# A change to a kernel

A Trainium2 kernel in raw Bass. Each change is traced through the code before it is run; then its result is given, and at the end why.

## The inputs

From the reference program:

~~~python
kernel_name = 'mk_xattn_ffn_d2_seqx_r8_659a2a'
~~~

The reference program's inputs, by name, type and shape:

~~~text
x: float32 [16, 56, 256]
ctx_2048: float32 [16, 1500, 256]
L0_xattn_Wq: float32 [256, 256]
L0_xattn_bq: float32 [256]
L0_xattn_Wkv: float32 [256, 512]
L0_xattn_bkv: float32 [512]
L0_xattn_Wp: float32 [256, 256]
L0_xattn_bp: float32 [256]
L0_ffn_gate_w: float32 [256, 32]
L0_ffn_wg: float32 [32, 256, 96]
L0_ffn_wu: float32 [32, 256, 96]
L0_ffn_wd: float32 [32, 96, 256]
L0_ffn_sg: float32 [256, 192]
L0_ffn_su: float32 [256, 192]
L0_ffn_sd: float32 [192, 256]
L1_xattn_decay: float32 []
L1_xattn_W_in: float32 [256, 256]
L1_xattn_b_in: float32 [256]
L1_xattn_W_out: float32 [256, 256]
L1_xattn_b_out: float32 [256]
L1_xattn_gamma: float32 [256]
L1_xattn_beta: float32 [256]
L1_ffn_router_w: float32 [8, 256]
L1_ffn_w1: float32 [8, 352, 256]
L1_ffn_w2: float32 [8, 256, 176]
~~~

## The kernel

This version passes the check below. Parts that the changes do not touch are left out, as marked.

~~~python
import math
from contextlib import ExitStack
import concourse.bass as bass
from concourse import mybir
BATCH, SEQ, DIM = 16, 56, 256
TOK = BATCH * SEQ
LCTX = 1500
NKEY = BATCH * LCTX
HEADS, HDIM = 16, 16
P = 128
NC = DIM // P
TT = 2 * SEQ
NTT = TOK // TT
HALF = TOK // 2
TPH = HALF // TT
KT = 125
GEN = 4
# ... lines 18 to 20 left out
CT = 24
CK = CT * KT
NCH = NKEY // CK
QB = P
NQB = TOK // QB
# ... lines 26 to 30 left out
SROWS = 6
# ... lines 32 to 41 left out
WGROUP = 6
BANK = 512
ROUND = 12582912.0
HALFWORD = 8388608.0 + 25600.0
# ... lines 46 to 50 left out
def build(nc, t):
# ... lines 52 to 56 left out
    def semaphore(name):
        return stages[-1].enter_context(nc.semaphore(name))
# ... lines 59 to 64 left out
    def two(name):
        return [semaphore(f"{name}{u}") for u in range(2)]
# ... lines 67 to 73 left out
    def dve_done(ins):
        ins.then_inc(dve_wrote, 1)
        dve.wait_ge(dve_wrote, 1).then_inc(dve_wrote, -1)
# ... lines 77 to 128 left out
    class LayerNorm:
# ... lines 130 to 135 left out
        def on_dve(self):
# ... lines 137 to 142 left out
            dve.tensor_scalar(self.std[:, :], self.mv[:, :, 1], EPS, None, ALU.add).then_inc(self.var_ready, 1)
# ... lines 144 to 168 left out
    def queries():
# ... lines 170 to 176 left out
        scale = sbuf(st, "q_scale_sb", [TT, NTT * HEADS])
# ... lines 178 to 183 left out
        h_ready, h_turned, hT_ready, q_ready = (
            semaphore(n) for n in ("hq_ready", "hq_turned", "hTq_ready", "q_ready"))
# ... lines 186 to 216 left out
        def dve_program():
# ... lines 218 to 238 left out
            def part(i):
# ... lines 240 to 270 left out
    def keys_and_values():
# ... lines 272 to 299 left out
        def part(i, u):
# ... lines 301 to 313 left out
        def sp_program():
            def load_ctx(n, u):
                sp.dma_start(cx[u][:, :, :], ctxT[:, :, bass.ds(n * GK, GK)]).then_inc(cx_ld[u], 16)
            def step(n, g, s, load, more, before):
# ... lines 318 to 321 left out
                if u == 1:
                    sp.wait_ge(v_ready, 1).then_inc(v_ready, -1)
                    sp.dma_start(v_raw[:, bass.ds(g, 1), :, :].rearrange("h o p n -> p h (o n)"),
                                 kv[s // 2][:, HEADS:, :, :].rearrange("p h t d -> p h (t d)")).then_inc(v_out[s // 2], 16)
# ... lines 326 to 334 left out
        def pe_program():
            def project(u):
                pe.wait_ge(cx_ld[u], 16).then_inc(cx_ld[u], -16)
                for i in range(GEN):
                    pe.wait_ge(kv_bank_free, 1).then_inc(kv_bank_free, -1)
                    for c in range(NC):
                        last = pe.matmul(psk[:, i, :], cx[u][:, c, i * KT:(i + 1) * KT], wkv[:, c, :],
                                         start=(c == 0), stop=(c == NC - 1))
                    last.then_inc(kv_ready, 1)
            def turn(u):
# ... lines 345 to 351 left out
            def step(n, g, s, load, more, before):
# ... lines 353 to 355 left out
                if before:
                    turn(1 - u)
# ... lines 358 to 360 left out
            turn(1)
            pe.wait_ge(kv_bank_free, GEN).then_inc(kv_bank_free, -GEN)
            pe.wait_ge(rows_free, 1).then_inc(rows_free, -1)
        def dve_program():
            def step(n, g, s, load, more, before):
                u, b, lo = s % 2, s // 2, s % 2 * GEN
                if u == 0:
                    dve.wait_ge(v_out[b], 16).then_inc(v_out[b], -16)
                for i in range(GEN):
                    dve.wait_ge(kv_ready, 1).then_inc(kv_ready, -1)
                    last = dve.tensor_tensor(kv[b][:, :, lo + i, :], psk[:, i, :].rearrange("p (g d) -> p g d", d=HDIM),
                                             bkv[:, :].rearrange("p (g d) -> p g d", d=HDIM), ALU.add)
# ... lines 373 to 379 left out
                kg = kv[b][:, 0:HEADS, lo:lo + GEN, :].rearrange("p h t d -> p t h d")
                vg = kv[b][:, HEADS:, lo:lo + GEN, :].rearrange("p h t d -> p h d t")
# ... lines 382 to 385 left out
                dve.tensor_scalar(of_step(k_scale, n), by_tile, 1.0 / QMAX, TINY, ALU.mult, ALU.max)
                dve_done(dve.tensor_tensor(v_amax[:, :], v_amax[:, :], v_top[:, :], ALU.max))
                inv = k_inv[:, bass.ds(n * GEN, GEN), :]
                dve_done(dve.reciprocal(inv, of_step(k_scale, n)))
                k4 = scaled[u][:, :].rearrange("p (t h d) -> p t h d", t=GEN, d=HDIM)
                dve_done(dve.tensor_tensor(k4, kg, per_head(inv), ALU.mult))
                dve.wait_ge(parts_free, 1).then_inc(parts_free, -1)
                dve.tensor_scalar(parts[u][:, :, 0:DIM], scaled[u][:, :].rearrange("p (t n) -> p t n", t=GEN),
                                  ROUND, ROUND, ALU.add, ALU.subtract).then_inc(kr_ready, 1)
# ... lines 395 to 399 left out
        def pool_program():
            def step(n, g, s, load, more, before):
# ... lines 402 to 404 left out
                pool.tensor_tensor(q4, ints(u), per_head(of_step(k_scale, n)), ALU.mult).then_inc(kq_ready, 1)
                pool.wait_ge(high_ready, 1).then_inc(high_ready, -1)
                pool.tensor_tensor(r4, q4, part(0, u), ALU.subtract).then_inc(rest_ready, 1)
                pool.wait_ge(mid_ready, 1).then_inc(mid_ready, -1)
                pool.tensor_tensor(part(2, u), r4, part(1, u), ALU.subtract).then_inc(low_ready, 1)
            over_steps(pool, step)
        def act_program():
            def store_rows(n, u):
# ... lines 413 to 420 left out
                act.dma_start(k_rows.rearrange("(b p) n -> p b n", p=P)[:, :, bass.ds(n * GK, GK)],
                              rows[u][:, :, :]).then_inc(rows_out[u], 16)
            def step(n, g, s, load, more, before):
                u = s % 2
                act.wait_ge(kq_ready, 1).then_inc(kq_ready, -1)
                act.activation(part(0, u), by_head(kq[u]), ACT.Copy).then_inc(high_ready, 1)
                act.wait_ge(rest_ready, 1).then_inc(rest_ready, -1)
                act.activation(part(1, u), by_head(rest[u]), ACT.Copy).then_inc(mid_ready, 1)
# ... lines 429 to 447 left out
    LAST = (HEADS - 1) % (P // HDIM) * HDIM
    SPREAD = {(NCH - 2, 4): (0, 0), (NCH - 2, 12): (0, 1), (NCH - 1, 4): (1, 0), (NCH - 1, 12): (1, 1)}
    SLOTS = 8
    LAG = 5
    QUART = HALF // 2
    UNITS = NQB * NPIECE
    SCORES = NCH * UNITS
    EARLY = (1, 0, 1, 0, 1, 1, 0, 1, 1, 1, 1, 1)
    STEPS = NCH * CT
# ... lines 457 to 462 stand in the diff
        st = ExitStack()
        k1 = [sbuf(st, f"k1_{u}", [ROWS1 + MROWS, CK + P - KT], bf16) for u in range(2)]
        k2 = [sbuf(st, f"k2_{u}", [MROWS, CK + P - KT], bf16) for u in range(2)]
# ... lines 466 to 468 left out
        vt = [sbuf(st, f"vt{u}", [KT, CT, HDIM], f16) for u in range(2)]
# ... lines 470 to 473 left out
        e = [sbuf(st, f"e{i}", [P, 2, HALF]) for i in range(SLOTS)]
        r = [sbuf(st, f"r{i}", [KT, 2, HALF]) for i in range(SLOTS)]
        zeros = sbuf(st, "zeros", [KT, HALF], bf16)
        sq = sbuf(st, "sq", [QB, NQB, HEADS])
        unit_max = sbuf(st, "unit_max", [QB, NQB, NCH * NPIECE])
# ... lines 479 to 481 left out
        z = sbuf(st, "attn_z_sb", [HEADS - 1, 4, HALF])
# ... lines 483 to 486 left out
        head_sel = sbuf(st, "head_sel", [HEADS, DIM])
# ... lines 488 to 492 left out
        TB = HEADS * NKEY // KT // P
        t_parts = sbuf(s1st, "t_parts", [KT, PARTS, HEADS, NKEY // KT], bf16)
        t_rows_sb = sbuf(s1st, "t_rows_sb", [P, PARTS, TB, KT], bf16)
        s1st.close()
        keep = sbuf(st, "keep", [P, LCTX])
        ones_c = raw[:, :, :].rearrange("p a n -> p (a n)")[:, 0:LCTX]
        weight = sbuf(st, "weight", [P, LCTX])
        wsum = sbuf(st, "wsum", [P, 1])
        cb = [sbuf(st, f"cb{u}", [P, NC, LCTX]) for u in range(2)]
        prod = weight
        csum = sbuf(st, "csum", [P, NC])
        ctx_sum = sbuf(st, "ctx_sum", [P, NC, BATCH])
        w_in = sbuf(st, "w_in", [P, NC, DIM])
        w_out = sbuf(st, "w_out", [P, NC, DIM])
        b_in = sbuf(st, "b_in", [P, NC])
        b_out = sbuf(st, "b_out", [BATCH, DIM])
        mean = sbuf(st, "mean_state", [P, NC, BATCH])
# ... lines 510 to 512 left out
        psav = psum(st, "ps_av", [P, BANK])
        last_banks = (ps2[0], ps1[3], ps2[1], ps2[2])
        ps_t = [x[:, :].bitcast(bf16).rearrange("p (i k) -> p i k", k=P) for x in ps2]
        vr_ld, vr_free, v_all_ready, v_inv_ready, less_ready = (
            semaphore(n) for n in ("vr_ld", "vr_free", "v_all_ready", "v_inv_ready", "less_ready"))
        vt_ready, vs_ready, zt_ready = semaphore("vt_ready"), semaphore("vs_ready"), semaphore("zt_ready")
        t_ready, t_turned, t_copied, t_stored = (
            semaphore(n) for n in ("t_ready", "t_turned", "t_copied", "t_stored"))
        k1_ld, k1_free, k2_ld, k2_free, sk_ld, v_free, q1_ld, q1_free, q2_ld, q2_free, cb_ld, cb_free = (
            two(n) for n in ("k1_ld", "k1_free", "k2_ld", "k2_free", "sk_ld", "v_free",
                             "q1_ld", "q1_free", "q2_ld", "q2_free", "cb_ld", "cb_free"))
        e_wrote = semaphore("e_wrote")
        s2_ready, s1_ready, s1_free = (semaphore(n) for n in ("s2_ready", "s1_ready", "s1_free"))
        pair_ready = semaphore("pair_ready")
        z_landed, raw_landed, raw_free, wp_landed, wp_last_landed, bp_landed = (
            semaphore(n) for n in ("z_landed", "raw_landed", "raw_free", "wp_landed", "wp_last_landed", "bp_landed"))
        z_ready, z_spread, scales_turned, wp_ready, wp_scaled, heads_ready = (
# ... lines 530 to 536 stand in the diff
            semaphore(n) for n in ("sums_done", "av_ready", "av_kept", "av_stored"))
        bias_landed, w_landed, sq_landed = semaphore("bias_landed"), semaphore("w_landed"), semaphore("sq_landed")
        b_in_ready, x_sum_ready, mean_ready, proj_ready, summary_ready = (
            semaphore(n) for n in ("b_in_ready", "x_sum_ready", "mean_ready", "proj_ready", "summary_ready"))
        class Turn:
            def __init__(self):
                self.used, self.banks = 0, 4
            def next(self):
                self.used += 1
                return ps1[self.used % self.banks]
        def pieces(step, second, more):
# ... lines 548 to 552 left out
            lo = sum(EARLY[:step - MAIN])
            return [(True, n) for n in range(lo, lo + EARLY[step - MAIN])] if more else []
        def value_steps(j, second, more):
            few = [i for i in range(SLOTS + 7, CT) if len(pieces(j * CT + i, second, more)) < 2]
            return (few[0], few[-1]) if len(few) > 1 else (SLOTS + 7, CT - 2)
        def score_bank(i, g, both):
            return last_banks[(2 * i + g) % 4] if both else ps2[(2 * i + g) % 3]
        def over_chunks(chunk):
            for j in range(NCH):
                chunk(j, j % 2, j == 0, j == NCH - 1)
        def over_heads(head):
            head(0, None, None, 0, True)
            head(1, 0, None, 1, True)
            for h in range(2, HEADS):
                head(h, h - 1, h - 2, h % 2, h < HEADS - 1)
            head(None, HEADS - 1, HEADS - 2, 0, False)
        def sp_program():
            def load_queries(h, y):
                sp.wait_ge(q1_free[y], 1).then_inc(q1_free[y], -1)
                for i in range(PARTS):
                    lo = ROWS1 + i * HDIM
                    sp.dma_start(q1[y][lo:lo + HDIM, :], q_rows[bass.ds(h * QROWS, HDIM), :]).then_inc(q1_ld[y], 16)
            def load_scaled_queries(h, y):
                sp.wait_ge(q2_free[y], 1).then_inc(q2_free[y], -1)
                sp.dma_start(q2[y][SROWS:MROWS, :], q_rows[bass.ds(h * QROWS + HDIM, HROWS), :])\
                  .then_inc(q2_ld[y], 16)
            def load_first(h, j, u):
                sp.wait_ge(k1_free[u], 1).then_inc(k1_free[u], -1)
                sp.dma_start(k1[u][ROWS1:ROWS1 + HROWS, 0:CK],
                             k_rows[bass.ds(h * HROWS + DIM, HROWS), bass.ds(j * CK, CK)]).then_inc(k1_ld[u], 16)
            def load_second(h, j, u):
                sp.wait_ge(k2_free[u], 1).then_inc(k2_free[u], -1)
                for i in range(PARTS):
                    lo = SROWS + i * HDIM
                    sp.dma_start(k2[u][lo:lo + HDIM, 0:CK],
                                 k_rows[bass.ds(h * HDIM, HDIM), bass.ds(j * CK, CK)]).then_inc(k2_ld[u], 16)
                sp.dma_start(k2[u][0:SROWS, 0:CK],
                             t_rows[:, bass.ds(h * (NKEY // KT) + j * CT, CT), :].rearrange("r t k -> r (t k)"))\
                  .then_inc(k2_ld[u], 16)
                sp.dma_start(sk[u][:, :], k_scale[:, bass.ds(h, 1), bass.ds(j * CT, CT)]
                             .rearrange("p o t -> p (o t)")).then_inc(sk_ld[u], 16)
            def load_pair(h, j, u):
                sp.wait_ge(k1_free[u], 1).then_inc(k1_free[u], -1)
                for i in range(PARTS):
                    lo = ROWS1 + SROWS + i * HDIM
                    sp.dma_start(k1[u][lo:lo + HDIM, 0:CK],
                                 k_rows[bass.ds(h * HDIM, HDIM), bass.ds(j * CK, CK)]).then_inc(k1_ld[u], 16)
                sp.dma_start(k1[u][ROWS1:ROWS1 + SROWS, 0:CK],
                             t_rows[:, bass.ds(h * (NKEY // KT) + j * CT, CT), :].rearrange("r t k -> r (t k)"))\
                  .then_inc(k1_ld[u], 16)
            def load_paired_queries(h, y):
                sp.wait_ge(q1_free[y], 1).then_inc(q1_free[y], -1)
                sp.dma_start(q1[y][ROWS1 + SROWS:ROWS1 + MROWS, :], q_rows[bass.ds(h * QROWS + HDIM, HROWS), :])\
                  .then_inc(q1_ld[y], 16)
            def load_values(h, j):
                groups = CT // VGEN
                sp.wait_ge(vr_free, 1).then_inc(vr_free, -1)
                sp.dma_start(vr[:, :, :].rearrange("p (g t) d -> p g (t d)", t=VGEN),
                             v_raw[bass.ds(h, 1), bass.ds(j * groups, groups), :, :].rearrange("h g p n -> p (h g) n"))\
                  .then_inc(vr_ld, 16)
            def load_context(b, u):
                sp.wait_ge(cb_free[u], 1).then_inc(cb_free[u], -1)
                sp.dma_start(cb[u][:, :, :], ctxT[:, :, bass.ds(b * LCTX, LCTX)]).then_inc(cb_ld[u], 16)
            def load_summary_weights():
                with nc.allow_non_contiguous_dma(reason="a bias as columns, once"):
                    sp.dma_start(b_in[:, :], t["L1_xattn_b_in"].rearrange("(c p) -> p c", p=P)).then_inc(bias_landed, 16)
                sp.dma_start(b_out[:, :], bcast(t["L1_xattn_b_out"], BATCH)).then_inc(bias_landed, 16)
# ... lines 620 to 626 left out
            def load_kept_sums():
                sp.wait_ge(av_stored, 128)
                sp.dma_start(z[:, :, :], attn_z[:, 0:HEADS - 1, :].rearrange("g h n -> h g n")).then_inc(z_landed, 16)
# ... lines 630 to 632 left out
            def store_sums(h):
                sp.wait_ge(av_kept, 1).then_inc(av_kept, -1)
                for c in range(4):
                    sp.dma_start(attn_sums[c // 2, c % 2, bass.ds(h * HDIM, HDIM), :],
                                 av[c * QUAD:c * QUAD + HDIM, :]).then_inc(av_stored, 16)
                    sp.dma_start(attn_z[c, bass.ds(h, 1), :], av[c * QUAD + HDIM:c * QUAD + WIDE, :])\
                      .then_inc(av_stored, 16)
            def head(h1, h2, finished, y, more):
                def chunk(j, u, head_start, last):
                    if h1 is not None:
                        load_first(h1, j, u)
                        if head_start:
                            load_queries(h1, y)
                    if h2 is not None:
                        load_values(h2, j)
                        load_second(h2, j, u)
                    if h1 is None:
                        if head_start:
                            load_paired_queries(h2, y)
                        load_pair(h2, j, u)
                    if h1 is not None and j == 1:
                        load_scaled_queries(h1, y)
                    if finished is not None and j == 2:
                        store_sums(finished)
                    if h1 is None and j == 4:
                        load_kept_sums()
                    if h1 is None:
                        load_context(j * 2, 0)
                        load_context(j * 2 + 1, 1)
                        if head_start:
                            load_summary_weights()
                if h2 is not None and finished is None:
                    sp.wait_ge(t_stored, 16 * SROWS).then_inc(t_stored, -16 * SROWS)
                over_chunks(chunk)
# ... lines 667 to 672 left out
            for g in range(2):
                sp.dma_start(wp_last[g * QUAD:g * QUAD + HDIM, :], wp[LAST:P, NC - 1, :]).then_inc(wp_last_landed, 16)
            for u in range(2):
                sp.wait_ge(q1_free[u], 1).then_inc(q1_free[u], -1)
                sp.wait_ge(q2_free[u], 1).then_inc(q2_free[u], -1)
                sp.wait_ge(k1_free[u], 1).then_inc(k1_free[u], -1)
                sp.wait_ge(k2_free[u], 1).then_inc(k2_free[u], -1)
# ... lines 680 to 689 stand in the diff
                        pe.sem_inc(q2_free[y], 1)
            def score(i, g, u, y):
                pe.matmul(score_bank(i, g, False)[:, 0:HALF], k2[u][:, i * KT:i * KT + P],
# ... lines 693 to 699 stand in the diff
                        pe.sem_inc(q1_free[y], 1)
            def score_pair(i, u, y):
                rows = slice(ROWS1, ROWS1 + MROWS)
                pe.matmul(score_bank(i, 0, True)[:, 0:HALF], k2[u][:, i * KT:i * KT + P], q2[1 - y][:, 0:HALF],
# ... lines 704 to 706 left out
            def piece(n, y):
                j, at, b = n // UNITS, n % UNITS // NQB, n % NQB
                u = j % 2
                ps = turn.next()
                rows = slice(ROWS1, ROWS1 + HROWS)
                if n == 0:
                    pe.wait_ge(q1_ld[y], 48).then_inc(q1_ld[y], -48)
                if n % UNITS == 0:
                    pe.wait_ge(k1_ld[u], 16).then_inc(k1_ld[u], -16)
# ... lines 716 to 735 stand in the diff
                        last = pe.matmul(psav[c:c + WIDE, lo:hi], zt[u][0:ONES_ROW + 1, i + s, :],
                                         e[(i + s) % SLOTS][0:ONES_ROW + 1, g, lo:hi],
                                         start=False, stop=False, skip_group_check=True, tile_position=(0, c))
                if head_end:
                    pe_done(last)
                    pe.sem_inc(e_free, 2)
                    pe.sem_inc(sums_done, 1)
                elif part == 1:
                    last.then_inc(e_free, 2)
# ... lines 745 to 747 left out
            def clear_sums():
                for g in range(4):
                    pe.matmul(psav[g * QUAD:(g + 1) * QUAD, 0:HALF], zeros[:, 0:QUAD], zeros[:, :],
                              start=True, stop=True, tile_position=(0, g * QUAD))
            def shift_rows(places):
                pe.wait_ge(shift_ready, 1).then_inc(shift_ready, -1)
                for lo in (0, 4):
                    ps = turn.next()
                    pe.wait_ge(s1_free, 1).then_inc(s1_free, -1)
                    for at in places:
                        for b in range(lo, min(lo + 4, NQB)):
                            last = pe.matmul(ps[at:at + SROWS, (b - lo) * QB:(b - lo + 1) * QB], shift_parts[:, b, :],
                                             ident_b[:, :], start=True, stop=True, tile_position=(0, at))
                    last.then_inc(shift_turned, 1)
            def turn_t_rows(n):
# ... lines 763 to 766 left out
                for i in range(8):
                    part, b = divmod(n * 8 + i, TB)
                    flat = t_parts[:, part, :, :].rearrange("p h t -> p (h t)")
                    last = pe.transpose(ps_t[n % 3][:, i, 0:KT], flat[:, b::TB], ident_b[0:KT, 0:KT])
                last.then_inc(t_turned, 1)
            def sum_values(u, half):
                pe.wait_ge(vt_ready, 1).then_inc(vt_ready, -1)
                flat = vt[u][:, :, :].rearrange("p t d -> p (t d)")
                ps = turn.next()
# ... lines 776 to 778 left out
            def turn_scales():
                ps = turn.next()
                pe.wait_ge(s1_free, 1).then_inc(s1_free, -1)
                for c in range(NC):
                    last = pe.matmul(ps[:, c:c + 1], v_scale[0:1, c * P:(c + 1) * P], one[:, :], start=True, stop=True)
                last.then_inc(scales_turned, 1)
            def spread_z(c, g):
                rows = P if c == 0 else LAST
                ps = turn.next()
                if (c, g) == (0, 0):
                    pe.wait_ge(z_ready, 1).then_inc(z_ready, -1)
                pe.wait_ge(s1_free, 1).then_inc(s1_free, -1)
                pe.matmul(ps[0:rows, 0:HALF], head_sel[0:HEADS - 1, c * P:c * P + rows], z[:, g, :],
                          start=True, stop=True).then_inc(z_spread, 1)
            def project(tiles):
                for i in tiles:
# ... lines 795 to 797 left out
                    for c in range(NC):
# ... lines 799 to 801 left out
            def project_last():
                pe.wait_ge(fold_ready, 1).then_inc(fold_ready, -1)
                pe.wait_ge(av_ready, 1).then_inc(av_ready, -1)
                for weights, ps, ready in ((fold_z, ps2[0], z_folded), (fold, ps2[1], av_folded)):
                    for g in range(2):
                        last = pe.matmul(ps[g * QUAD:g * QUAD + HDIM, 0:HALF], weights[:, g, :], av[:, :],
# ... lines 808 to 819 left out
            def head(h1, h2, finished, y, more):
                first, second = h1 is not None, h2 is not None
                def step_sums(i, u, head_start):
                    at = i - LAG - (1 - i % 2)
                    if not second:
                        return
                    if head_start and i == LAG:
                        if finished is not None:
# ... lines 828 to 836 stand in the diff
                        pe.wait_ge(q2_ld[1 - y], 16).then_inc(q2_ld[1 - y], -16)
                        pe.wait_ge(q2_ready, 1).then_inc(q2_ready, -1)
                    if second:
                        pe.wait_ge(k2_ld[u], 64).then_inc(k2_ld[u], -64)
                    if not first:
                        pe.wait_ge(k1_ld[u], 64).then_inc(k1_ld[u], -64)
                    for i in range(CT) if not first else ():
                        if i < 2 and head_start:
                            for w, g in (((CT - 2, 1),), ((CT - 1, 0), (CT - 1, 1)))[i]:
                                exponentials(w, g, 1 - u, y, True)
# ... lines 847 to 850 left out
                        if (j, i) == (NCH - 2, 0):
# ... lines 852 to 854 left out
                        step_sums(i, u, head_start)
                        if i in summed:
                            sum_values(1 - u, summed.index(i))
                    for i in range(CT) if first else ():
# ... lines 859 to 861 left out
                        for g in range(2):
                            if second:
                                w = i - 1 - (g == 0)
                                if w >= 0:
                                    exponentials(w, 1 - g, u, 1 - y, last)
                                elif not head_start:
                                    exponentials(w + CT, 1 - g, 1 - u, 1 - y, False)
                                elif finished is not None:
                                    exponentials(w + CT, 1 - g, 1 - u, y, True)
                                score(i, g, u, 1 - y)
                            if g == 0:
                                step_sums(i, u, head_start)
                                if i in summed:
                                    sum_values(1 - u, summed.index(i))
# ... lines 876 to 883 left out
                if not first:
                    pe.wait_ge(s1_free, 4).then_inc(s1_free, -1)
                    turn.banks = 3
                    pe.wait_ge(q1_ld[y], 16).then_inc(q1_ld[y], -16)
                over_chunks(chunk)
# ... lines 889 to 892 left out
            def last_exponentials(i):
                for g in range(2):
                    paired_exponentials(i, g, 1, 0, True)
            pe.wait_ge(w_landed, 32).then_inc(w_landed, -32)
            pe.wait_ge(b_in_ready, 1).then_inc(b_in_ready, -1)
            pe.wait_ge(s1_free, 3).then_inc(s1_free, -3)
            for m in range(NC):
                for c in range(NC):
                    last = pe.matmul(ps1[0][:, m * BATCH:(m + 1) * BATCH], w_in[:, c, m * P:(m + 1) * P], ctx_sum[:, c, :],
# ... lines 902 to 922 stand in the diff
                if i == 0:
                    act.wait_ge(sk_ld[u], 16).then_inc(sk_ld[u], -16)
                if i % 2 == 0:
                    act.wait_ge(e_free, 2).then_inc(e_free, -2)
                    if v_used and i == SLOTS - 2:
                        act.sem_inc(v_free[1 - u], 1)
                for g in range(2):
                    ready = pair_ready if both and g == 1 else s2_ready
                    act.wait_ge(ready, 1).then_inc(ready, -1)
                    act.activation(e[i % SLOTS][0:KT, g, :], score_bank(i, g, both)[0:KT, 0:HALF], ACT.Exp,
                                   scale=sk[u][:, i:i + 1]).then_inc(e_wrote, 1)
            def copy_t_rows(n):
                act.wait_ge(t_turned, 1).then_inc(t_turned, -1)
                part, b = divmod(n * 8, TB)
                act.activation(t_rows_sb[:, part, b:b + 8, :], ps_t[n % 3][:, :, 0:KT], ACT.Copy).then_inc(t_wrote, 1)
                act.wait_ge(t_wrote, 1).then_inc(t_wrote, -1)
                act.sem_inc(t_copied, 1)
                if b == TB - 8:
                    for r in ((0, 1, 2), (3, 4), (5,))[part]:
                        act.dma_start(t_rows[r].rearrange("(q b) k -> q b k", b=TB), t_rows_sb[:, part, :, :])\
                           .then_inc(t_stored, 16)
            def copy_sums():
                act.wait_ge(sums_done, 1).then_inc(sums_done, -1)
                act.wait_ge(av_stored, 128).then_inc(av_stored, -128)
                act.activation(av[:, :], psav[:, 0:HALF], ACT.Copy).then_inc(av_ready, 1)
            def head(h1, h2, finished, y, more):
                def chunk(j, u, head_start, last):
                    if h2 is None:
                        return
                    for i in range(CT):
                        scores(i, u, not head_start or finished is not None, h1 is None)
                        if head_start and finished is not None and i == LAG - 2:
                            copy_sums()
# ... lines 956 to 958 left out
                over_chunks(chunk)
# ... lines 960 to 964 left out
            act.wait_ge(e_free, SLOTS).then_inc(e_free, -SLOTS)
            act.wait_ge(v_free[0], 1).then_inc(v_free[0], -1)
        def dve_program():
            turn = Turn()
            def piece(n, y):
                j, at, b = n // UNITS, n % UNITS // NQB, n % NQB
                ps = turn.next()
                dve.wait_ge(s1_ready, 1).then_inc(s1_ready, -1)
                top = dve.tensor_reduce(unit_max[:, b, j * NPIECE + at:j * NPIECE + at + 1], ps[:, 0:SB], axis=AX.X,
# ... lines 974 to 982 left out
            def head_max(h1):
                dve_done(dve.tensor_reduce(run_max[:, :], unit_max[:, :, :], axis=AX.X, op=ALU.max))
                dve_done(dve.tensor_tensor(shift[:, :], run_max[:, :],
                                           sq[:, :, bass.ds(h1, 1)].rearrange("p b o -> p (b o)"), ALU.mult))
                dve_done(dve.tensor_scalar(shift[:, :], shift[:, :], -1.0, LOG255, ALU.mult, ALU.add))
# ... lines 988 to 995 left out
            def shift_rows(y, pair):
                for lo, hi in ((0, BANK), (BANK, TOK)):
                    ps = turn.next()
                    dve.wait_ge(shift_turned, 1).then_inc(shift_turned, -1)
                    if pair:
                        rows = slice(ROWS1, ROWS1 + SROWS)
                        dve_done(dve.tensor_copy(q1[1 - y][rows, lo:hi], ps[rows, 0:hi - lo]))
                    copied = dve.tensor_copy(q2[y][0:SROWS, lo:hi], ps[0:SROWS, 0:hi - lo])
                    copied.then_inc(s1_free, 1) if lo == 0 else dve_done(copied)
                dve.sem_inc(s1_free, 1)
                dve.sem_inc(q2_ready, 1)
            def value_sums(u, half):
                ps = turn.next()
# ... lines 1009 to 1017 left out
            def value_scales():
                dve.wait_ge(v_all_ready, 1).then_inc(v_all_ready, -1)
                dve_done(dve.tensor_scalar(v_scale[:, :], v_all[:, :], 1.0 / QMAX, TINY, ALU.mult, ALU.max))
                dve.reciprocal(v_inv[:, :], v_scale[:, :]).then_inc(v_inv_ready, 1)
            def weights():
                dve_done(dve.memset(ones_c[:, :], 1.0))
                dve.wait_ge(decay_ready, 1).then_inc(decay_ready, -1)
                dve_done(dve.tensor_scalar(keep[:, :], ones_c[:, :], decay[:, 0:1], None, ALU.mult))
# ... lines 1026 to 1046 stand in the diff
                dve.wait_ge(scales_turned, 1).then_inc(scales_turned, -1)
                for c in range(NC):
                    last = dve.tensor_tensor(wp[:, c, :], wp[:, c, :], ps[:, c:c + 1].to_broadcast([P, DIM]), ALU.mult)
                dve_done(last)
                dve.sem_inc(s1_free, 1)
                dve.sem_inc(wp_ready, 1)
                dve.sem_inc(wp_scaled, 1)
            def add_steps(c):
                rows = P if c == 0 else LAST
                dve.wait_ge(raw_landed, 64).then_inc(raw_landed, -64)
                dve_done(dve.tensor_tensor(raw[0:rows, 0:2, :], raw[0:rows, 0:2, :], raw[0:rows, 2:4, :], ALU.add))
            def normalise(c, g):
                rows = P if c == 0 else LAST
                ps = turn.next()
                dve.wait_ge(z_spread, 1).then_inc(z_spread, -1)
                dve_done(dve.tensor_tensor(hT[0:rows, c, g * HALF:(g + 1) * HALF], raw[0:rows, g, :], ps[0:rows, 0:HALF],
                                           ALU.mult))
                dve.sem_inc(s1_free, 1)
                if (c, g) == (0, 1):
                    dve.sem_inc(raw_free, 1)
            def add_bias():
                dve.wait_ge(bp_landed, 16).then_inc(bp_landed, -16)
# ... lines 1069 to 1076 stand in the diff
                    add_steps(j - (NCH - 2))
                if (j, i) in SPREAD:
# ... lines 1079 to 1084 stand in the diff
                dve_done(dve.reciprocal(attn_last[:, :], ps2[0][0:QUAD + HDIM, 0:HALF]))
                dve.wait_ge(av_folded, 1).then_inc(av_folded, -1)
                dve.tensor_tensor(attn_last[:, :], attn_last[:, :], ps2[1][0:QUAD + HDIM, 0:HALF], ALU.mult)\
                   .then_inc(last_ready, 1)
            def head(h1, h2, finished, y, more):
# ... lines 1090 to 1104 stand in the diff
                            head_max(h1)
                        if first and step == MAIN + 1:
                            high_part()
                        if first and step == MAIN + 3:
                            other_parts()
                        for ahead, n in todo[:-1]:
                            piece(n, 1 - y if ahead else y)
                        if i in summed:
                            value_sums(1 - u, summed.index(i))
                        for ahead, n in todo[-1:]:
                            piece(n, 1 - y if ahead else y)
                        if first and step == MAIN + TURNED:
                            shift_rows(y, not more)
                        if not second and last and i == 0:
                            value_scales()
                over_chunks(chunk)
            for u in range(2):
                dve.sem_inc(k1_free[u], 1)
                dve.sem_inc(k2_free[u], 1)
                dve.sem_inc(q1_free[u], 1)
                dve.sem_inc(q2_free[u], 1)
# ... lines 1126 to 1132 stand in the diff
                dve.tensor_tensor(fold[:, g, :], ident[:, lo:lo + HDIM], ident[:, lo + 2 * QUAD:lo + 2 * QUAD + HDIM], ALU.add)
                lo += HDIM
                last = dve.tensor_tensor(fold_z[:, g, :], ident[:, lo:lo + 1].to_broadcast([P, HDIM]),
                                         ident[:, lo + 2 * QUAD:lo + 2 * QUAD + 1].to_broadcast([P, HDIM]), ALU.add)
# ... lines 1137 to 1144 stand in the diff
                                         ALU.add, ALU.mult)
            last.then_inc(mean_ready, 1)
            dve.wait_ge(proj_ready, 1).then_inc(proj_ready, -1)
            dve.tensor_tensor(summary[:, :], ps1[1][0:BATCH, 0:DIM], b_out[:, :], ALU.add).then_inc(summary_ready, 1)
            last_head()
# ... lines 1150 to 1157 stand in the diff
                if half == 0:
                    pool.wait_ge(vr_ld, 16).then_inc(vr_ld, -16)
                part = vr[:, half * VTILES:(half + 1) * VTILES, :]
                pool_done(pool.tensor_tensor(part, part,
                                             v_inv[:, bass.ds(h * HDIM, HDIM)].rearrange("p (o d) -> p o d", o=1)
                                             .to_broadcast([KT, VTILES, HDIM]), ALU.mult))
            def whole_values(u, half):
                if half == 0:
                    pool.wait_ge(v_free[u], 1).then_inc(v_free[u], -1)
                tiles = slice(half * VTILES, (half + 1) * VTILES)
                pool_done(pool.tensor_scalar(vt[u][:, tiles, :], vr[:, tiles, :], ROUND, ROUND, ALU.add, ALU.subtract))
# ... lines 1169 to 1177 stand in the diff
                        whole_values(1 - u, WHOLE.index(i))
            def scale_parts():
                high, mid, low = (t_parts[:, i, :, :].rearrange("p h t -> p t h") for i in range(PARTS))
                pool_done(pool.tensor_copy(high, k_inv[:, :, :]))
# ... lines 1182 to 1202 left out
            for i in range(SLOTS):
                pool_done(pool.memset(e[i][3 * QUAD:, :, :], OFFSET))
            pool.sem_inc(ones_ready, 1)
            pool.partition_all_reduce(v_all[:, :], v_amax[:, :], KT, bass.bass_isa.ReduceOp.absmax)\
                .then_inc(v_all_ready, 1)
            for u in range(2):
                pool.sem_inc(v_free[u], 1)
            pool.sem_inc(vr_free, 1)
            pool.wait_ge(v_inv_ready, 1).then_inc(v_inv_ready, -1)
            for half in range(2):
# ... lines 1213 to 1221 stand in the diff
        dve_program()
        pool_program()
        st.close()
    stage(attention)
    key_st.close()
    class Experts:
        def __init__(self, st, tag, n_exp, f, ffn):
            self.n, self.f, self.ffn = n_exp, f, ffn
            self.tiles = [(lo, min(P, n_exp * f - lo)) for lo in range(0, n_exp * f, P)]
# ... lines 1231 to 1235 left out
            (self.sel_ready, self.parts_ready, self.comb_turned, self.comb_ready, self.gate_full, self.w_full,
             self.up_full, self.gate_ready, self.w_read, self.hid_ready, self.dn_done) = (
                semaphore(n + tag) for n in ("sel_ready", "cparts_ready", "comb_turned", "comb_ready", "gate_full",
# ... lines 1239 to 1242 left out
        def on_sp(self, w_gu, w_dn, used=None):
            for i, ld in enumerate(self.w_ld):
                lo, hi = i * WGROUP, min((i + 1) * WGROUP, len(self.tiles))
                if used is not None:
                    sp.wait_ge(used, 1).then_inc(used, -1)
                sp.dma_start(self.ffn.gu_w[:, lo:hi, :], w_gu[:, lo:hi, :]).then_inc(ld, 16)
                sp.dma_start(self.ffn.dn_w[:, lo:hi, :], w_dn[:, lo:hi, :]).then_inc(ld, 16)
# ... lines 1250 to 1262 left out
        def on_pe(self, hT, used=None):
            ffn = self.ffn
            def inner(ps, x, n, g, lo):
                for c in range(NC):
                    at = c * 2 * P + lo
                    last = pe.matmul(ps[0:n, 0:HALF], ffn.gu_w[:, x, at:at + n], hT[:, c, g * HALF:(g + 1) * HALF],
                                     start=(c == 0), stop=(c == NC - 1))
                return last
            def spread(x, n, g):
                lo = self.tiles[x][0]
                pe.matmul(ffn.ps_w[0:n, 0:HALF], self.sel[:, lo:lo + n], self.combT[:, g * HALF:(g + 1) * HALF],
# ... lines 1274 to 1326 left out
        def on_dve(self):
            ffn = self.ffn
            for h, x, n, g in self.halves():
                dve.wait_ge(self.gate_ready, 1).then_inc(self.gate_ready, -1)
                dve.wait_ge(self.w_full, 1).then_inc(self.w_full, -1)
                dve_done(dve.tensor_tensor(ffn.weighted[h % 2][0:n, :], ffn.ps_w[0:n, 0:HALF], ffn.gate[0:n, :], ALU.mult))
# ... lines 1333 to 1336 left out
                dve.tensor_tensor(ffn.hid[h % 2][0:n, :], ffn.ps_up[0:n, 0:HALF], ffn.weighted[h % 2][0:n, :], ALU.mult)\
                   .then_inc(self.hid_ready, 1)
            dve.wait_ge(self.dn_done, 2).then_inc(self.dn_done, -2)
            dve_done(dve.tensor_tensor(resid[:, :, :], resid[:, :, :], ffn.ps_down, ALU.add))
    class HiddenLayers:
        def __init__(self, st, psa, psb):
            self.gu_w = sbuf(st, "gu_w", [P, FT0, NC * 2 * P])
# ... lines 1344 to 1369 left out
    def first_block(st, h, hT, ps, psb, experts, used):
        comb = experts.comb
        gw = sbuf(st, "gate_w", [P, NC, N_EXP0])
# ... lines 1373 to 1421 left out
    def second_block(st, h, hT, ps, psb, experts, used):
# ... lines 1423 to 1436 left out
        rw_landed, gb_landed, sel_ready, summed = (
            semaphore(n) for n in ("rw_landed", "gb_landed", "sel_ready", "summed"))
# ... lines 1439 to 1501 left out
    def epilogue():
# ... lines 1503 to 1508 left out
        first, second = Experts(st, "0", N_ALL0, F0, ffn), Experts(st, "1", N_EXP1, F1, ffn)
# ... lines 1510 to 1557 left out
~~~

## The check

Each version is built for the chip and then run in the instruction-level simulator with its race detector on. The run must end, and the outputs must be finite and agree with the reference within bounds. A version can fail by a data race, a semaphore race, a deadlock, NaN or inf, wrong values, a read of memory that it has not written, or a refusal by the build. The simulator fills memory that was never written with NaN and refuses most reads of bytes that still belong to an earlier tile.

## Change 1, to the kernel above

~~~diff
--- before.py
+++ after.py
@@ -457,6 +457,7 @@
     MAIN = STEPS - len(EARLY)
     TURNED = len(EARLY) // 2
     SCALED, WHOLE = (5, 8), (SLOTS + 2, SLOTS + 5)
+    WEIGHED = (0, 4, 8, 12)
     VTILES = CT // 2
     VCOLS = CT * HDIM // 2
     def attention():
@@ -530,7 +531,8 @@
             semaphore(n) for n in ("z_ready", "z_spread", "scales_turned", "wp_ready", "wp_scaled", "heads_ready"))
         fold_ready, z_folded, av_folded, last_ready = (
             semaphore(n) for n in ("fold_ready", "z_folded", "av_folded", "last_ready"))
-        e_ready, e_free, r_ready, r_free = (semaphore(n) for n in ("e_ready", "e_free", "r_ready", "r_free"))
+        e_ready, e_free, r_ready, e_odd, r_odd = (
+            semaphore(n) for n in ("e_ready", "e_free", "r_ready", "e_odd", "r_odd"))
         ones_ready, decay_landed, decay_ready = (semaphore(n) for n in ("ones_ready", "decay_landed", "decay_ready"))
         shift_ready, shift_turned, q2_ready = (semaphore(n) for n in ("shift_ready", "shift_turned", "q2_ready"))
         sums_done, av_ready, av_kept, av_stored = (
@@ -680,10 +682,10 @@
                 sp.wait_ge(cb_free[u], 1).then_inc(cb_free[u], -1)
         def pe_program():
             turn = Turn()
-            def exponentials(i, g, u, y, last):
+            def exponentials(i, g, u, y, last, shared=False):
                 pe.wait_ge(e_wrote, 1).then_inc(e_wrote, -1)
                 if g == 1:
-                    pe.sem_inc(e_ready, 1)
+                    pe.sem_inc(e_odd if shared and i % 2 else e_ready, 1)
                 if g == 1 and i == CT - 1:
                     pe.sem_inc(k2_free[u], 1)
                     if last:
@@ -693,7 +695,7 @@
                           q2[y][:, g * HALF:(g + 1) * HALF], start=True, stop=True,
                           tile_position=(0, 0)).then_inc(s2_ready, 1)
             def paired_exponentials(i, g, u, y, last):
-                exponentials(i, g, u, 1 - y, last)
+                exponentials(i, g, u, 1 - y, last, shared=True)
                 if g == 1 and i == CT - 1:
                     pe.sem_inc(k1_free[u], 1)
                     if last:
@@ -716,20 +718,22 @@
                 pe.wait_ge(s1_free, 1).then_inc(s1_free, -1)
                 pe.matmul(ps[:, 0:SB], q1[y][rows, b * QB:(b + 1) * QB], k1[u][rows, at * SB:(at + 1) * SB],
                           start=True, stop=True, tile_position=(ROWS1, 0)).then_inc(s1_ready, 1)
-            def sums(i, u, part, head_end=False):
+            def sums(i, u, part, head_end=False, shared=False):
                 lo, hi = part * QUART, (part + 1) * QUART
                 if part == 0:
-                    pe.wait_ge(r_ready, 2).then_inc(r_ready, -2)
+                    if shared:
+                        pe.wait_ge(r_ready, 1).then_inc(r_ready, -1)
+                        pe.wait_ge(r_odd, 1).then_inc(r_odd, -1)
+                    else:
+                        pe.wait_ge(r_ready, 2).then_inc(r_ready, -2)
                     if i == 0:
                         pe.wait_ge(zt_ready, 1).then_inc(zt_ready, -1)
                 for s in range(2):
                     words = r[(i + s) % SLOTS][:, :, :].bitcast(f16)
                     for g in range(2):
                         c = (2 * s + g) * QUAD
-                        last = pe.matmul(psav[c:c + HDIM, lo:hi], vt[u][:, i + s, :], words[:, g, 2 * lo:2 * hi:2],
+                        pe.matmul(psav[c:c + HDIM, lo:hi], vt[u][:, i + s, :], words[:, g, 2 * lo:2 * hi:2],
                                          start=False, stop=False, skip_group_check=True, tile_position=(0, c))
-                if part == 1:
-                    last.then_inc(r_free, 2)
                 for s in range(2):
                     for g in range(2):
                         c = (2 * s + g) * QUAD
@@ -828,9 +832,10 @@
                             sums_read()
                         clear_sums()
                     if at >= 0:
-                        sums(at, u, 1 - i % 2)
+                        sums(at, u, 1 - i % 2, shared=not first)
                     elif not head_start or finished is not None:
-                        sums(at + CT, 1 - u, 1 - i % 2, head_end=head_start and i == LAG - 1)
+                        sums(at + CT, 1 - u, 1 - i % 2, head_end=head_start and i == LAG - 1,
+                             shared=not first and not head_start)
                 def chunk(j, u, head_start, last):
                     summed = value_steps(j, second, more) if (last if not second else first or not last) else ()
                     if second and head_start:
@@ -902,21 +907,21 @@
                                      start=(c == 0), stop=(c == NC - 1))
             last.then_inc(x_sum_ready, 1)
             last_exponentials(CT - 2)
-            sums(CT - 6, 1, 1)
+            sums(CT - 6, 1, 1, shared=True)
+            last_exponentials(CT - 1)
+            pe.wait_ge(heads_ready, 1).then_inc(heads_ready, -1)
+            pe.wait_ge(wp_ready, 1).then_inc(wp_ready, -1)
+            sums(CT - 4, 1, 0, shared=True)
             pe.wait_ge(mean_ready, 1).then_inc(mean_ready, -1)
             for c in range(NC):
                 last = pe.matmul(ps1[1][0:BATCH, 0:DIM], mean[:, c, :], w_out[:, c, :],
                                  start=(c == 0), stop=(c == NC - 1))
             last.then_inc(proj_ready, 1)
-            last_exponentials(CT - 1)
-            pe.wait_ge(heads_ready, 1).then_inc(heads_ready, -1)
-            pe.wait_ge(wp_ready, 1).then_inc(wp_ready, -1)
-            sums(CT - 4, 1, 0)
             project((4, 5))
-            sums(CT - 4, 1, 1)
+            sums(CT - 4, 1, 1, shared=True)
             project((6, 7))
-            sums(CT - 2, 1, 0)
-            sums(CT - 2, 1, 1, head_end=True)
+            sums(CT - 2, 1, 0, shared=True)
+            sums(CT - 2, 1, 1, head_end=True, shared=True)
             project_last()
         def act_program():
             def scores(i, u, v_used, both):
@@ -1026,21 +1031,28 @@
                 dve_done(dve.tensor_tensor_scan(weight[:, :], keep[:, :], ones_c[:, :], 0.0, ALU.mult, ALU.add))
                 dve_done(dve.tensor_reduce(wsum[:, :], weight[:, :], axis=AX.X, op=ALU.add))
                 dve_done(dve.tensor_copy(keep[:, :], weight[:, ::-1]))
-            def weigh_context(b, u):
-                dve.wait_ge(cb_ld[u], 16).then_inc(cb_ld[u], -16)
-                for c in range(NC):
-                    dve_done(dve.tensor_tensor_reduce(out=prod[:, :], in0=cb[u][:, c, :], in1=keep[:, :], scale=1.0,
-                                                      scalar=0.0, op0=ALU.mult, op1=ALU.add,
-                                                      accum_out=csum[:, c:c + 1]))
-                dve.sem_inc(cb_free[u], 1)
-                dve_done(dve.tensor_copy(ctx_sum[:, :, bass.ds(b, 1)], csum[:, :].rearrange("p (c o) -> p c o", o=1)))
-            def invert_z():
+            def rounded(i):
+                dve.wait_ge(e_odd, 1).then_inc(e_odd, -1)
+                dve.tensor_scalar(r[i % SLOTS][:, :, :], e[i % SLOTS][0:KT, :, :], 1.0, HALFWORD, ALU.mult, ALU.add)\
+                   .then_inc(r_odd, 1)
+            def weigh_context(b, c):
+                u = b % 2
+                if c == 0:
+                    dve.wait_ge(cb_ld[u], 16).then_inc(cb_ld[u], -16)
+                dve_done(dve.tensor_tensor_reduce(out=prod[:, :], in0=cb[u][:, c, :], in1=keep[:, :], scale=1.0,
+                                                  scalar=0.0, op0=ALU.mult, op1=ALU.add,
+                                                  accum_out=csum[:, c:c + 1]))
+                if c == NC - 1:
+                    dve.sem_inc(cb_free[u], 1)
+                    dve_done(dve.tensor_copy(ctx_sum[:, :, b], csum[:, :]))
+            def add_z():
                 dve.wait_ge(z_landed, 16).then_inc(z_landed, -16)
                 dve_done(dve.tensor_tensor(z[:, 0:2, :], z[:, 0:2, :], z[:, 2:4, :], ALU.add))
-                for i in range(4):
-                    part = z[:, i // 2, i % 2 * QUART:(i % 2 + 1) * QUART]
-                    last = dve.reciprocal(part, part)
-                last.then_inc(z_ready, 1)
+            def invert_part(i):
+                part = z[:, i // 2, i % 2 * QUART:(i % 2 + 1) * QUART]
+                dve_done(dve.reciprocal(part, part))
+                if i == 3:
+                    dve.sem_inc(z_ready, 1)
             def scale_projection():
                 ps = turn.next()
                 dve.wait_ge(wp_landed, 16).then_inc(wp_landed, -16)
@@ -1069,8 +1081,10 @@
                 dve_done(dve.tensor_tensor(resid[:, :, :], resid[:, :, :], bp[:, :].rearrange("p (o d) -> p o d", o=1)
                                            .to_broadcast([TT, NTT, DIM]), ALU.add))
             def kept_sums(j, i):
-                if (j, i) == (NCH - 3, 8):
-                    invert_z()
+                if j == NCH - 3 and i == 2:
+                    add_z()
+                if j == NCH - 3 and i in (6, 10, 14, 18):
+                    invert_part((i - 6) // 4)
                 if (j, i) == (NCH - 2, 0):
                     scale_projection()
                 if j >= NCH - 2 and i == 2:
@@ -1079,6 +1093,10 @@
                     normalise(*SPREAD[j, i])
                 if (j, i) == (NCH - 1, CT - 1):
                     dve.sem_inc(heads_ready, 1)
+                if (j, i) == (NCH - 1, CT - 8):
+                    dve.wait_ge(bias_landed, 32).then_inc(bias_landed, -32)
+                    dve.tensor_scalar(b_in[:, :], b_in[:, :], wsum[:, 0:1], None, ALU.mult).then_inc(b_in_ready, 1)
+                if (j, i) == (NCH - 1, CT - 6):
                     add_bias()
             def last_head():
                 dve.wait_ge(z_folded, 1).then_inc(z_folded, -1)
@@ -1090,15 +1108,16 @@
                 first, second = h1 is not None, h2 is not None
                 def chunk(j, u, head_start, last):
                     summed = value_steps(j, second, more) if (last if not second else first or not last) else ()
-                    if not first:
-                        if head_start:
-                            turn.banks = 3
-                            weights()
-                        weigh_context(j * 2, 0)
-                        weigh_context(j * 2 + 1, 1)
+                    if not first and head_start:
+                        turn.banks = 3
+                        weights()
                     for i in range(CT):
                         step = j * CT + i
                         todo = pieces(step, second, more) if first else []
+                        if not first and i % 2 == 1:
+                            rounded(i)
+                        if not first and i in WEIGHED:
+                            weigh_context(j * 2 + WEIGHED.index(i) // NC, WEIGHED.index(i) % NC)
                         if not first:
                             kept_sums(j, i)
                         if first and step == MAIN:
@@ -1126,7 +1145,6 @@
                 dve.sem_inc(cb_free[u], 1)
             dve.sem_inc(s1_free, 4)
             dve.sem_inc(e_free, SLOTS)
-            dve.sem_inc(r_free, SLOTS)
             dve.sem_inc(av_stored, 128)
             for g in range(2):
                 lo = g * QUAD
@@ -1137,8 +1155,6 @@
             last.then_inc(fold_ready, 1)
             dve.wait_ge(sq_landed, 16).then_inc(sq_landed, -16)
             over_heads(head)
-            dve.wait_ge(bias_landed, 32).then_inc(bias_landed, -32)
-            dve.tensor_scalar(b_in[:, :], b_in[:, :], wsum[:, 0:1], None, ALU.mult).then_inc(b_in_ready, 1)
             dve.wait_ge(x_sum_ready, 1).then_inc(x_sum_ready, -1)
             for m in range(NC):
                 last = dve.tensor_scalar(mean[:, m, :], ps1[0][:, m * BATCH:(m + 1) * BATCH], b_in[:, m:m + 1], 1.0 / LCTX,
@@ -1150,8 +1166,6 @@
         def pool_program():
             def rounded(i):
                 pool.wait_ge(e_ready, 1).then_inc(e_ready, -1)
-                if i % 2 == 0:
-                    pool.wait_ge(r_free, 2).then_inc(r_free, -2)
                 pool.tensor_scalar(r[i % SLOTS][:, :, :], e[i % SLOTS][0:KT, :, :], 1.0, HALFWORD, ALU.mult, ALU.add)\
                     .then_inc(r_ready, 1)
             def scaled_values(h, half):
@@ -1169,9 +1183,10 @@
                 pool.sem_inc(vt_ready, 1)
                 if half == 1:
                     pool.sem_inc(vr_free, 1)
-            def chunk(u, h):
+            def chunk(u, h, shared):
                 for i in range(CT):
-                    rounded(i)
+                    if not shared or i % 2 == 0:
+                        rounded(i)
                     if h is not None and i in SCALED:
                         scaled_values(h, SCALED.index(i))
                     if h is not None and i in WHOLE:
@@ -1213,9 +1228,8 @@
                 scaled_values(0, half)
                 whole_values(0, half)
             for n in range(1, HEADS * NCH + 1):
-                chunk((n - 1) % 2, n // NCH if n < HEADS * NCH else None)
+                chunk((n - 1) % 2, n // NCH if n < HEADS * NCH else None, n > (HEADS - 1) * NCH)
             pool.wait_ge(vr_free, 1).then_inc(vr_free, -1)
-            pool.wait_ge(r_free, SLOTS).then_inc(r_free, -SLOTS)
         sp_program()
         pe_program()
         act_program()
~~~

### Trace

1. The hunks in order:
   - `WEIGHED` added.
   - Semaphore `r_free` is dropped; `e_odd` and `r_odd` are new.
   - PE `exponentials` routes odd, shared steps to `e_odd`; `paired_exponentials` passes `shared=True`.
   - `sums` waits `r_ready` 1 plus `r_odd` 1 when shared, and no longer increments `r_free`.
   - `step_sums` passes `shared`.
   - PE tail: the `mean_ready` wait and the `ps1[1]` matmul move after `last_exponentials(CT - 1)` and `sums(CT - 4, 1, 0)`.
   - DVE gains `rounded`, writing odd `r` slots. `weigh_context` is split per (b, c), and the inversion of `z` into `add_z` and four parts.
   - `kept_sums`: new schedule, with the `b_in` scaling and `add_bias` inside chunk 7.
   - The DVE chunk loop calls these. The `r_free` seed goes, and the `b_in` code after `over_heads` goes.
   - Pool loses the `r_free` waits and skips odd steps when shared.

2. Which head is shared? NCH = 24000/3000 = 8. Pool uses `n > (HEADS - 1) * NCH`, so n = 121..128, all of head 15. The PE head with `h1 is None` has h2 = 15, and DVE uses `not first`. The three agree. Within that head, the leftovers of head 14 are `exponentials(w, g, 1 - u, y, True)` for w = 22, 23, with `shared` False. They go to `e_ready`, where Pool's n = 120 consumes all 24 steps.

3. Do the `sums` calls agree? In PE chunk 0 of the last head, i = 0..4 give at = -6, -4, -4, -2, -2. These are steps 18, 20, 20, 22, 22 of head 14, with `shared=not first and not head_start` = False. Each part 0 takes `r_ready` 2, filled by Pool's 20, 21 and then 22, 23 in order. At i = 5, at = 0 is shared: `r_ready` 1 from Pool step 0, `r_odd` 1 from DVE step 1. A middle trip, chunk 3, i = 1: at = -4, step 20 of chunk 2, shared True. The tail takes 20 and 22, both shared. That makes 96 pairs against 96 even Pool steps and 96 odd DVE steps. Each of the semaphores has one incrementing engine and one waiter. The cross-chunk paired calls are in left-out lines, but `paired_exponentials` always passes `shared=True`.

4. Does removing `r_free` let Pool overwrite `r[i % 8]` while PE reads it? In `sums` part 1 the `r` matmuls are issued before the `e` matmuls, and the last `e` matmul does `last.then_inc(e_free, 2)`. The Trainium skill's TensorE page states that MATMULs complete in program order, so `e_free` implies the `r` reads are finished. ACT then does `act.wait_ge(e_free, 2)` at even i before writing `e[i % SLOTS]`. `e_wrote` follows, PE relays it to `e_ready`, and only then does Pool write r. Example: Pool step 8 writes r[0]; e[0] for step 8 needs the `e_free` of `sums(0)` part 1. With `head_end`, `pe_done(last)` precedes `pe.sem_inc(e_free, 2)`. For the first eight writes no earlier reader of these slots exists, and `e_free` starts at 8. Closed by the `e_free` chain.

5. Does the same chain cover DVE's first write to an odd slot, e.g. r[1] at step 1 of n = 121? Its previous use is step 17 of n = 120, written by Pool. Pool signalled `r_ready`, PE read in `sums(16)`, `e_free` followed, then ACT step 0, `e_wrote`, and PE's `e_odd`. Both the overwrite of Pool's data and the PE read are ordered. The DVE read of e[1] is finished before reuse: PE waits `r_odd` at part 0, ahead of `e_free`.

6. Is the new DVE operation legal and equal? It is fp32 `tensor_scalar`, SBUF to SBUF, on partitions 0..124, with the immediates Pool used. The Trainium skill's VectorE page gives fp32 internal computation, so adding 8388608 + 25600 rounds in the same binade. DVE's neighbours never touch r, so the missing `dve_done` harms nothing there.

7. `weigh_context`: i = 0, 4, 8, 12 give (b, c) = (2j,0), (2j,1), (2j+1,0), (2j+1,1), with u = b % 2, matching `load_context(j * 2, 0)` and `(j * 2 + 1, 1)`. `cb_ld` is taken once, at c = 0. `cb_free` comes at c = 1, after a `dve_done`. The copy `ctx_sum[:, :, b]` is [P, 2] from [P, 2]. `wsum` is computed before prod overwrites weight.

8. Does DVE, now waiting on PE, close a cycle in the steady state? DVE `rounded(i)` needs PE's exponential i, about step i + 2. At step i + 2, PE sums need `r_odd` for at most i - 2, already issued. SP chunk j `load_context(2j+1, 1)` needs `cb_free[1]` from DVE (j-1, 12), hence PE chunk j-1 near step 13. The K loads of chunk j are issued before it. For its K loads PE in chunk j-1 needs only SP chunk j-1, which needs DVE (j-2, 12). DVE (j, 0) waits `cb_ld[0]`, whose SP issue needs `k2_free` from chunk j-2. No cycle.

9. `z`: SP loads it at chunk 4 behind `av_stored`; DVE waits `z_landed` at (5, 2). The parts fall at i = 6, 10, 14, 18, each with `dve_done`, then `z_ready`. DVE reaches (5, 18) after `rounded(17)`, which needs PE near (5, 19). The first spread is used from (6, 4). `scale_projection` at (6, 0) follows `rounded(23)` of chunk 5, PE near (6, 1), after the scales are turned. The exact PE places are in left-out lines; these margins fit DVE's own schedule.

10. The tail. PE waits `b_in_ready` before `last_exponentials(CT - 2)`. DVE gives it at (7, 16), needing only odd steps up to 15, and after the `ctx_sum` copy at i = 12 completed, so the x-sum matmul reads finished data. DVE then needs `e_odd` for 23. PE now runs `last_exponentials(CT - 1)` before `heads_ready` and `mean_ready`. DVE does `rounded(23)`, `heads_ready`, then waits `x_sum_ready`, already signalled, and gives `mean_ready`. PE's `sums(CT - 4, 1, 0)` needs odd step 21, issued. `proj_ready` follows and DVE goes on. Leaving `mean_ready` in its old place would have formed a cycle; the move removes it.

11. Is `b_in` read safely in the mean? Its multiply signals `b_in_ready`, PE waits it before `x_sum_ready`, and DVE waits that. `add_bias` at (7, 18) waits `bp_landed`; the issue line of that load is left out, so its place is not guessed. `ps1[1]` is still written after `mean_ready` and before `project((4, 5))`, as the order was.

12. Leftover counts: `r_free` has no remaining printed user. ACT still takes `e_free` 8 at the end, and `e_odd` and `r_odd` end at 0. One semaphore is added net, and no buffer.

13. Weighing: the riskiest new access is the write of `r[i % SLOTS]` without `r_free`. It is closed by `act.wait_ge(e_free, 2)` together with in-order matmul completion. The remaining exposure is a left-out load or bank choice around `add_bias` and the tail. The forecast is that the version passes.

Verdict before the run: it passes the check (chance of passing: 85 in 100).

### Result

The version passed the check. It also gave the right result on a Trainium2 chip.

## Why change 1 passed

A near version deadlocked:

~~~text
DeadlockException: Deadlock detected!
simulate(): machine quiescent with 5 timeline(s) still parked — deadlock:
  Core 0: PE waits for DVE, DVE waits for PE.
  The program has branches, so an instruction said to be still to come may never run.
  Core 0: PE is stuck at I-57260 (EventSemaphore, just before kernel.py:906): b_in_ready (Sem218) is 0 and must be >= 1. DVE I-84364 (TensorScalarPtr, kernel.py:1156) would add 1, but comes 4 instructions after I-84360, where DVE is stuck.
[cut]
~~~

From that version to this one:

~~~diff
--- before.py
+++ after.py
@@ -909,4 +909,8 @@
             last_exponentials(CT - 2)
             sums(CT - 6, 1, 1, shared=True)
+            last_exponentials(CT - 1)
+            pe.wait_ge(heads_ready, 1).then_inc(heads_ready, -1)
+            pe.wait_ge(wp_ready, 1).then_inc(wp_ready, -1)
+            sums(CT - 4, 1, 0, shared=True)
             pe.wait_ge(mean_ready, 1).then_inc(mean_ready, -1)
             for c in range(NC):
@@ -914,8 +918,4 @@
                                  start=(c == 0), stop=(c == NC - 1))
             last.then_inc(proj_ready, 1)
-            last_exponentials(CT - 1)
-            pe.wait_ge(heads_ready, 1).then_inc(heads_ready, -1)
-            pe.wait_ge(wp_ready, 1).then_inc(wp_ready, -1)
-            sums(CT - 4, 1, 0, shared=True)
             project((4, 5))
             sums(CT - 4, 1, 1, shared=True)
@@ -1094,4 +1094,7 @@
                 if (j, i) == (NCH - 1, CT - 1):
                     dve.sem_inc(heads_ready, 1)
+                if (j, i) == (NCH - 1, CT - 8):
+                    dve.wait_ge(bias_landed, 32).then_inc(bias_landed, -32)
+                    dve.tensor_scalar(b_in[:, :], b_in[:, :], wsum[:, 0:1], None, ALU.mult).then_inc(b_in_ready, 1)
                 if (j, i) == (NCH - 1, CT - 6):
                     add_bias()
@@ -1153,6 +1156,4 @@
             dve.wait_ge(sq_landed, 16).then_inc(sq_landed, -16)
             over_heads(head)
-            dve.wait_ge(bias_landed, 32).then_inc(bias_landed, -32)
-            dve.tensor_scalar(b_in[:, :], b_in[:, :], wsum[:, 0:1], None, ALU.mult).then_inc(b_in_ready, 1)
             dve.wait_ge(x_sum_ready, 1).then_inc(x_sum_ready, -1)
             for m in range(NC):
~~~

DVE now rounds the odd steps of the last head, so it waits on PE at `dve.wait_ge(e_odd, 1)`, and PE must hold back nothing that DVE needs first. The tightest place is the tail.

In the near version the `b_in_ready` increment stood after `over_heads(head)`, behind `rounded(23)`. PE waited for `b_in_ready` ahead of both `last_exponentials` calls, so step 23 never reached `e_odd`. The message fits. DVE is stuck at I-84360, likely the `e_odd` wait. Then come the rounding, `dve.sem_inc(heads_ready, 1)`, the `bias_landed` wait and I-84364, the multiply, four instructions later.

In this version the block `if (j, i) == (NCH - 1, CT - 8)` puts the multiply at step 16, where DVE has needed odd steps only up to 15. A second cycle is removed as well: `mean_ready` also comes after `rounded(23)`, and PE now issues `last_exponentials(CT - 1)` before waiting for it. That second cycle alone is not run.

Dropping `r_free` is safe because `e_free` follows the `r` matmuls, and the Trainium skill's TensorE page says MATMULs complete in program order. ACT waits for `e_free` before rewriting the slot of `e`. The rule on the cycle comes from the code and the message.

The trace in hindsight. The forecast was right. Step 10 decided it: it places `b_in_ready` at (7, 16), "needing only odd steps up to 15", and says that `mean_ready` in its old place "would have formed a cycle". Steps 4 and 5 close the removal of `r_free`. Steps 3, 8, 9 and 11 lean on left-out lines: the cross-chunk paired calls, the lag of "about step i + 2", the PE places of the spreads and the `bp_landed` load. The pass settles those doubts for the simulator, and the chip run gave the right result too.

To carry over. When work moves to an engine (here from Pool to DVE) and makes it wait on a third engine (here PE) whose tail it also feeds, list each semaphore that the third engine awaits there. Check that its increment stands before any wait of the new worker for something that the third engine issues only after that await.
